# A change to a kernel

A Trainium2 kernel in Tile for eight cores. Each change is traced through the code before it is run; then its result is given, and at the end why.

## The inputs

From the reference program:

~~~python
kernel_name = 'mk_macaron_d1_jaxref_r8_b209a5'
~~~

The reference program's inputs, by name, type and shape, before any split over the cores:

~~~text
L0_attn_hidden_states: bfloat16 [4, 256, 256]
L0_attn_Wq: bfloat16 [256, 256]
L0_attn_Wk: bfloat16 [256, 256]
L0_attn_Wv: bfloat16 [256, 256]
L0_attn_Wo: bfloat16 [256, 256]
L0_attn_learnable_bias: bfloat16 [32, 128]
L0_attn_softmax_offset: bfloat16 [32]
L0_ffn_gate_w: bfloat16 [64, 256]
L0_ffn_w_gate: bfloat16 [64, 256, 176]
L0_ffn_w_up: bfloat16 [64, 256, 176]
L0_ffn_w_down: bfloat16 [64, 176, 256]
L0_ffn_sw_gate: bfloat16 [256, 352]
L0_ffn_sw_up: bfloat16 [256, 352]
L0_ffn_sw_down: bfloat16 [352, 256]
~~~

## The kernel

This version passes the check below. Parts that the changes do not touch are left out, as marked.

~~~python
import numpy as np
import ml_dtypes
import concourse.bass as bass
from concourse import mybir
BF = mybir.dt.bfloat16
F32 = mybir.dt.float32
FR = mybir.dt.float32r
# ... lines 8 to 13 stand in the diff
def input_shard_spec():
    return {
        "L0_ffn_w_gate": (ALL, None, None),
        "L0_ffn_w_up": (ALL, None, None),
# ... lines 18 to 22 left out
def _constants():
    bf = ml_dtypes.bfloat16
    t = np.arange(128)
    tri = (t[:, None] < t[None, :]).astype(np.float32) - BIG * np.eye(128, dtype=np.float32)
    ceo = np.broadcast_to((t[None, :] >= 64), (128, 128)).astype(np.float32)
    coe = np.broadcast_to((t[:, None] < 64), (128, 128)).astype(np.float32)
# ... lines 29 to 31 left out
    sel = np.zeros((64, 16, 128), np.float32)
# ... lines 33 to 35 left out
    sel = sel.reshape(64, 2048).astype(bf)
# ... lines 37 to 57 left out
    return cb, sel, cf, a2.reshape(8, 128, 2048).astype(bf), rope, tt.astype(bf)
def kernel(tc, ins, outs):
    nc = tc.nc
    groups = [list(range(8))]
    x_d, out = ins["L0_attn_hidden_states"], outs[0]
    cb_n, sel_n, cf_n, a2_n, rope_n, tt_n = _constants()
    cb_d, sel_d, cf_d = nc.inline_tensor(cb_n, "c_cb"), nc.inline_tensor(sel_n, "c_sel"), nc.inline_tensor(cf_n, "c_cf")
# ... lines 65 to 71 stand in the diff
            return pb.tile([128, 1024], F32, name="ps2")
        x_all = wp.tile([128, 8, 256], BF, name="x_all")
        xv = x_d.rearrange("b (q p) h -> p b q h", q=4)
        xt = x_all[:].rearrange("p (b two) h -> p b two h", two=2)
        gw = wp.tile([64, 256], BF, name="gw")
        cb = wp.tile([128, 898], BF, name="cb")
        cf = wp.tile([128, 149], F32, name="cf")
        nc.sync.dma_start(out=xt[0:64, :, 0, :], in_=xv[:, :, 0, :])
        nc.scalar.dma_start(out=gw[:], in_=ins["L0_ffn_gate_w"][:, :])
# ... lines 81 to 85 left out
        wz = wp.tile([128, 512], BF, name="wz")
        nc.vector.memset(wz[:], 0.0)
        def warm(n, rhs=None):
            t = ps2()
            rhs = wz[:] if rhs is None else rhs
            for i in range(n):
                nc.tensor.matmul(t[:, 0:rhs.free_size()], rhs[:, 0:128] if False else wz[:, 0:128], rhs, start=True, stop=True)
        warm(8)
        pid_s = nc.sync.snap(nc.sync.partition_id())
        pid_v = nc.vector.snap(nc.vector.partition_id())
        half_s = nc.sync.snap(pid_s % 2)
        oth_v = nc.vector.snap((pid_v // 2) * 2 + ((pid_v % 2) * -1 + 1))
# ... lines 98 to 113 stand in the diff
        nc.sync.dma_start(out=sel[:], in_=sel_d[:, :])
        swdb = wp.tile([88, 4, 256], BF, name="swdb")
        nc.sync.dma_start(out=swdb[:], in_=ins["L0_ffn_sw_down"].rearrange("(c p) i -> p c i", c=4))
# ... lines 117 to 131 stand in the diff
        nc.vector.tensor_scalar(out=gmean[:], in0=gsum[:], scalar1=1.0 / 256, scalar2=None, op0=OP.mult)
        gc = sp.tile([64, 256], F32, name="gc")
        nc.vector.tensor_scalar(out=gc[:], in0=gw[:], scalar1=gmean[:], scalar2=None, op0=OP.subtract)
        gch = sp.tile([64, 256], BF, name="gch")
        nc.vector.tensor_copy(out=gch[:], in_=gc[:])
        gcl = sp.tile([64, 256], BF, name="gcl")
        nc.vector.tensor_tensor(out=gcl[:], in0=gc[:], in1=gch[:], op=OP.subtract)
# ... lines 139 to 180 stand in the diff
        def layernorm(dst, src, tag):
            st = sp.tile([128, 6], F32, name="st" + tag)
            mv = sp.tile([128, 2], F32, name="mv" + tag)
            nc.vector.bn_stats(out=st[:], in_=src)
            nc.vector.bn_aggr(out=mv[:], in_=st[:])
# ... lines 186 to 192 stand in the diff
            pcv = pc[:, 0:64].rearrange("p (r e) -> p r e", r=8)
            pc4 = pc[:, 0:64].rearrange("p (b two e) -> p b two e", two=2, e=8)
            m4 = mown[:].rearrange("p (b two) e -> p b two e", two=2)
            mm = [(pcv, tri, mown[:]),
                  (pc4[:, :, 0, :], ceo, m4[:, :, 1, :]),
                  (pc4[:, :, 1, :], coe, m4[:, :, 0, :])]
            for s in range(1, 4):
                for h in range(2):
# ... lines 201 to 206 stand in the diff
            io = iota.rearrange("p (c e) -> p c e", e=8).unsqueeze(1)
            for q in range(4):
                D = sp.tile([128, 2, 32, 8], BF, name="D%s%d" % (tag, q), tag="D%d" % q)
                nc.vector.tensor_tensor(out=D[:], in0=pos[:, 2 * q:2 * q + 2, :].unsqueeze(2).broadcast_to([128, 2, 32, 8]),
# ... lines 211 to 246 stand in the diff
            for r in range(8):
# ... lines 248 to 253 stand in the diff
            nc.vector.tensor_copy(out=bTr[:, 0], in_=gxr[:, 0])
            nc.scalar.copy(out=bTr[:, 1], in_=gxr[:, 1])
            sl = None
            pl = ps()
            if first:
                psr = ps()
                for r in range(8):
# ... lines 261 to 266 stand in the diff
                sl = sp.tile([128, 2, 2], F32, name="sl")
                nc.vector.tensor_copy(out=sl[:], in_=ps4)
# ... lines 269 to 283 stand in the diff
                n = 0
                for hc in range(2):
                    for v in vs:
# ... lines 287 to 323 stand in the diff
            nc.vector.reduce_sum(wsl[:], pk[:], axis=AX.X)
            nc.vector.reciprocal(out=sm[:], in_=sm[:])
            nc.vector.tensor_tensor(out=wsl[:], in0=wsl[:], in1=sm[:], op=OP.mult)
            if first:
                nc.vector.tensor_tensor(out=wsl[:], in0=wsl[:], in1=hr[:, :, 1], op=OP.mult)
            ys = []
# ... lines 330 to 340 stand in the diff
                if first:
                    nc.vector.scalar_tensor_tensor(out=y[:, 256:512], in0=py[:, 0:256], scalar=wsl[:, k:k + 1], in1=y[:, 0:256], op0=OP.mult, op1=OP.subtract)
                ys.append(y)
            return ys
        def gather(srcs, width, tag):
            alls = [sp.tile([128, 8, width], BF, name="all%s%d" % (tag, i)) for i in range(len(srcs))]
            with tc.collective(replica_groups=groups, shared_outs=[a[:] for a in alls], sems=len(srcs)) as cc:
                incs = []
                for a, s_, sem in zip(alls, srcs, cc.sems):
                    incs.append(cc.remote_dma_broadcast_einops(a[:], s_, remote_sem=sem, repeat="R p f -> S p R f"))
# ... lines 351 to 379 stand in the diff
                for c in range(4):
                    nc.tensor.matmul(pcs[i], hsT[:, c, 128 * i:128 * i + 128], swd_[:, c, :], start=(c == 0), stop=False)
            for k in range(nk):
                for i in range(nt):
                    for r in range(8):
# ... lines 385 to 443 stand in the diff
        h1 = half_s * 128
        for o, dst, delta in (
            (0, bt0[0:64, :, 0:64, :], 0), (1, bt0[64:128, :, 0:64, :], h1 - 64),
            (0, bt0[0:64, :, 64:128, :], h1 * -1 + 192), (1, bt0[64:128, :, 64:128, :], 128),
            (0, bt1[0:64], 0), (1, bt1[64:128], h1 * -1 + 64),
# ... lines 449 to 466 stand in the diff
        xn1 = sp.tile([128, 2, 256], F32, name="xn1")
        pt = ps()
        pt3 = pt[:].rearrange("p (c s) -> p c s", c=2)
# ... lines 470 to 472 left out
        for i in range(2):
            nc.vector.scalar_tensor_tensor(out=x1[:, i, :], in0=pcA[i][:, 0:256], scalar=0.25, in1=xo[:, i, :], op0=OP.mult, op1=OP.add)
            layernorm(xn1[:, i, :], x1[:, i, :], "t%d" % i)
            for hc in range(2):
                nc.tensor.transpose(pt3[:, hc, 128 * i:128 * i + 128], xn1[:, i, 128 * hc:128 * hc + 128], identf)
            src = pt3[:, :, 128 * i:128 * i + 128].rearrange("p c (b t) -> p c b t", b=2)
            for hc in range(2):
                dh = kv(x1h[:])[:, hc, :, i, ::-1]
                nc.scalar.copy(out=dh, in_=src[:, hc])
                nc.vector.tensor_tensor(out=kv(x1l[:])[:, hc, :, i, ::-1], in0=src[:, hc], in1=dh, op=OP.subtract)
        cs_k = rope[:].rearrange("p (v t) -> p v t", v=2)
        cs_q = rope[:].rearrange("p (v b o t) -> p v b o t", v=2, b=2, o=2)[:, :, :, 0, ::-1]
        qsb = sp.tile([128, 2, 2, 2, 64], F32, name="qsb", bufs=1)
        qr = sp.tile([128, 2, 2, 64], F32, name="qr")
# ... lines 487 to 493 stand in the diff
                n = 0
                for xh in (x1h, x1l):
                    for hc in range(2):
                        nc.tensor.matmul(pq4[:, v], W[:, hc, 128 * dc:128 * dc + 128], kv(xh[:])[:, hc, :, 0, ::-1], start=(n == 0), stop=(n == 3))
                        n += 1
            pk_ = ps()
            pk3 = pk_[:].rearrange("p (v t) -> p v t", v=2)
            for v, W in enumerate((wT[:, 1], wR[:, 1])):
                n = 0
                for xh in (x1h, x1l):
                    for hc in range(2):
                        nc.tensor.matmul(pk3[:, v, :], W[:, hc, 128 * dc:128 * dc + 128], xh[:, hc, :], start=(n == 0), stop=(n == 3))
                        n += 1
            nc.vector.tensor_tensor(out=qsb[:, dc], in0=pq4, in1=cs_q, op=OP.mult)
            nc.vector.tensor_tensor(out=qr[:, dc], in0=qsb[:, dc, 0], in1=qsb[:, dc, 1], op=OP.add)
            nc.vector.tensor_tensor(out=qe[:, dc], in0=qr[:, dc].rearrange("p b t -> p (b t)").unsqueeze(2).broadcast_to([128, 128, 4]),
# ... lines 510 to 515 stand in the diff
            n = 0
            for xh in (x1h, x1l):
                for hc in range(2):
                    nc.tensor.matmul(pv3[:, k, :], xh[:, hc, 128 * k:128 * k + 128], wT[:, 2, hc, :], start=(n == 0), stop=(n == 3))
# ... lines 520 to 550 stand in the diff
        pta3 = pta[:, 0:256].rearrange("p (c s) -> p c s", c=2)
        aoT = sp.tile([128, 2, 128], FR, name="aoT")
        pw2 = ps()
        for dc in range(2):
            hh = slice(16 * dc, 16 * dc + 16)
            nc.vector.tensor_tensor(out=den[:, hh], in0=po3[dc][:, :, 8], in1=eoff[:, hh], op=OP.add)
            nc.vector.reciprocal(out=den[:, hh], in_=den[:, hh])
            nc.scalar.copy(out=ao[:, hh, :], in_=po3[dc][:, :, 9:17])
            nc.vector.tensor_tensor(out=ao[:, hh, :], in0=po3[dc][:, :, 0:8], in1=ao[:, hh, :], op=OP.add)
            nc.vector.tensor_tensor(out=ao[:, hh, :], in0=ao[:, hh, :], in1=den[:, hh].unsqueeze(2).broadcast_to([128, 16, 8]), op=OP.mult)
            nc.tensor.transpose(pta3[:, dc, :], ao[:, hh, :].rearrange("p h d -> p (h d)"), identf)
            nc.scalar.copy(out=aoT[:, dc], in_=pta3[:, dc])
            nc.tensor.matmul(pw2[:, 0:256], aoT[:, dc, :], woT[:, dc, :], start=(dc == 0), stop=(dc == 1))
        x2 = sp.tile([128, 256], F32, name="x2")
        nc.vector.tensor_tensor(out=x2[:], in0=x1[:, 0, :], in1=pw2[:, 0:256], op=OP.add)
        pk2 = sp.tile([128, 320], BF, name="pk2")
# ... lines 567 to 587 stand in the diff
        nc.vector.scalar_tensor_tensor(out=x3[:], in0=pcB[:, 0:256], scalar=0.25, in1=x2[:], op0=OP.mult, op1=OP.add)
        (oa,) = gather([x3[:]], 256, "o")
        ov = out.rearrange("b (q p) h -> p b q h", q=4)
        ot = oa[:].rearrange("p (b two) h -> p b two h", two=2)
# ... lines 592 to 595 left out
~~~

## The check

Each version is built for the chip and then run in the instruction-level simulator with its race detector on. The run must end, and the outputs must be finite and agree with the reference within bounds. A version can fail by a data race, a semaphore race, a deadlock, NaN or inf, wrong values, a read of memory that it has not written, or a refusal by the build. The simulator fills memory that was never written with NaN and refuses most reads of bytes that still belong to an earlier tile. Tile gives a tile its slot at its first write; tiles of one tag take their slots in the order in which the code first writes them, while other ready work may be reordered; a deadlock over slots is found when the kernel is built.

## Change 1, to the kernel above

~~~diff
--- before.py
+++ after.py
@@ -8,6 +8,7 @@
 AF = mybir.ActivationFunctionType
 OP = mybir.AluOpType
 AX = mybir.AxisListType
+ET = mybir.EngineType
 BIG = 2048.0
 NEG = -30000.0
 ALL = ("core_a", "core_b", "hbm")
@@ -65,7 +66,8 @@
     a2_d, rope_d, tt_d = nc.inline_tensor(a2_n, "c_a2"), nc.inline_tensor(rope_n, "c_rope"), nc.inline_tensor(tt_n, "c_tt")
     tbl = nc.dram_tensor("bias_tbl", [8, 512, 4], BF)
     with tc.sbuf_pool(name="w", bufs=1) as wp, tc.sbuf_pool(name="s", bufs=1) as sp, \
-            tc.psum_pool(name="pa", bufs=4) as pa, tc.psum_pool(name="pb", bufs=2) as pb:
+            tc.psum_pool(name="pa", bufs=4) as pa, tc.psum_pool(name="pb", bufs=2) as pb, \
+            tc.manual_schedule(engines={ET.PE, ET.DVE, ET.Activation, ET.Pool}):
         def ps():
             return pa.tile([128, 512], F32, name="ps")
         def ps2():
@@ -98,16 +100,18 @@
         ident, tri, ones, ceo, coe = (cb[:, 128 * i:128 * i + 128] for i in range(5))
         iota, comb = cb[:, 640:896], cb[:4, 896:898]
         identf, cvec, mask4, maske = cf[:, 0:128], cf[:, 128:129], cf[:, 129:133], cf[:, 133:149]
-        wgu = wp.tile([128, 2, 8, 352], BF, name="wgu")
+        lb = wp.tile([32, 128], BF, name="lb")
+        nc.sync.dma_start(out=lb[:], in_=ins["L0_attn_learnable_bias"][:, :])
+        nc.sync.dma_start(out=tbl[:, :, :], in_=tt_d[:, :, :])
+        wgu = wp.tile([128, 2, 8, 2, 176], BF, name="wgu")
+        for j, nm in enumerate(("L0_ffn_w_gate", "L0_ffn_w_up")):
+            nc.sync.dma_start(out=wgu[:, j].rearrange("p e c i -> p e (c i)"), in_=ins[nm].rearrange("e (p c) i -> p e (c i)", c=2))
         wd = wp.tile([88, 2, 8, 256], BF, name="wd")
-        for nm, o in (("L0_ffn_w_gate", 0), ("L0_ffn_w_up", 176)):
-            for hc in range(2):
-                nc.sync.dma_start(out=wgu[:, hc, :, o:o + 176], in_=ins[nm].rearrange("e (c p) i -> c p e i", c=2)[hc])
-        swb = wp.tile([128, 2, 704], BF, name="swb")
-        nc.sync.dma_start(out=swb[:, :, 0:352], in_=ins["L0_ffn_sw_gate"].rearrange("(c p) i -> p c i", c=2))
-        nc.sync.dma_start(out=swb[:, :, 352:704], in_=ins["L0_ffn_sw_up"].rearrange("(c p) i -> p c i", c=2))
         for ic in range(2):
             nc.sync.dma_start(out=wd[:, ic], in_=ins["L0_ffn_w_down"].rearrange("e (c p) h -> c p e h", c=2)[ic])
+        swb = wp.tile([128, 2, 2, 352], BF, name="swb")
+        nc.sync.dma_start(out=swb[:, 0], in_=ins["L0_ffn_sw_gate"].rearrange("(p c) i -> p c i", c=2))
+        nc.sync.dma_start(out=swb[:, 1], in_=ins["L0_ffn_sw_up"].rearrange("(p c) i -> p c i", c=2))
         a2 = wp.tile([128, 8, 256], BF, name="a2")
         nc.sync.dma_start(out=a2[:], in_=a2_d[bass.ds(pid_s, 1), :, :].rearrange("a p (r c) -> p (a r) c", r=8))
         sel = wp.tile([64, 2048], BF, name="sel")
@@ -117,15 +121,24 @@
         wqkvo = wp.tile([128, 4, 2, 256], BF, name="wqkvo")
         for i, nm in enumerate(("Wq", "Wk", "Wv", "Wo")):
             nc.sync.dma_start(out=wqkvo[:, i], in_=ins["L0_attn_" + nm].rearrange("(c p) i -> p c i", c=2))
-        lb = wp.tile([32, 128], BF, name="lb")
-        nc.sync.dma_start(out=lb[:], in_=ins["L0_attn_learnable_bias"][:, :])
-        nc.sync.dma_start(out=tbl[:, :, :], in_=tt_d[:, :, :])
         rope = wp.tile([128, 512], F32, name="rope")
         nc.sync.dma_start(out=rope[:], in_=rope_d[bass.ds(pid_s, 1), :, :].rearrange("a p c -> p (a c)"))
         offb = wp.tile([128, 32], BF, name="offb")
         nc.sync.dma_start(out=offb[:], in_=ins["L0_attn_softmax_offset"][None, :].broadcast_to([128, 32]))
         mhalf = wp.tile([128, 8], F32, name="mhalf")
         nc.gpsimd.memset(mhalf[:], -0.5)
+        bigt = wp.tile([128, 1], F32, name="bigt")
+        nc.gpsimd.memset(bigt[:], BIG)
+        pfs, pls = [], []
+        for j in range(3):
+            pf = wp.tile([128, 1024], F32, name="pf%d" % j)
+            pl_ = wp.tile([128, 1024], BF, name="pl%d" % j)
+            nc.gpsimd.memset(pf[:, 0:256], 0.0)
+            nc.gpsimd.memset(pl_[:, 0:256], 0.0)
+            pfs.append(pf)
+            pls.append(pl_)
+        va = wp.tile([128, 2, 32, 18], BF, name="va")
+        nc.gpsimd.memset(va[:, :, :, 8:9], 1.0)
         gsum = sp.tile([64, 1], F32, name="gsum")
         nc.vector.reduce_sum(gsum[:], gw[:], axis=AX.X)
         gmean = sp.tile([64, 1], F32, name="gmean")
@@ -139,42 +152,58 @@
         pg = pa.tile([128, 2, 3, 64], BF, name="ps")
         for hc in range(2):
             for j, src in enumerate((gch, gcl, gw)):
-                nc.tensor.transpose(pg[:, hc, j, :], src[:, 128 * hc:128 * hc + 128], ident[:64, :64])
+                nc.tensor.transpose(pg[:, hc, j, :], src[:, hc::2], ident[:64, :64])
         gwT = wp.tile([128, 2, 3, 64], BF, name="gwT")
         nc.vector.tensor_copy(out=gwT[:], in_=pg[:])
         gwTf = wp.tile([128, 2, 64], F32, name="gwTf")
         maskA = sp.tile([128, 8, 64], BF, name="maskA")
         top8 = sp.tile([128, 8, 8], F32, name="top8")
-        mvx = sp.tile([128, 8, 2], F32, name="mvx")
-        plog = ps()
-        plog3 = plog[:].rearrange("p (r e) -> p r e", r=8)
+        mvx = sp.tile([128, 4, 2], F32, name="mvx")
+        sx = sp.tile([128, 4], F32, name="sx")
+        vx = sp.tile([128, 4], F32, name="vx")
+        sv = sp.tile([128, 8, 2], F32, name="sv")
         xT = sp.tile([128, 2, 4, 2, 128], BF, name="xT")
-        def xstat(r):
+        sve = sv[:].rearrange("p (b two) v -> p two b v", two=2)
+        def xstat(b):
             st = sp.tile([128, 6], F32, name="stx", bufs=2)
-            nc.vector.bn_stats(out=st[:], in_=x_all[:, r, :])
-            nc.vector.bn_aggr(out=mvx[:, r, :], in_=st[:])
+            nc.vector.bn_stats(out=st[:], in_=x_all[:, 2 * b, :])
+            nc.vector.bn_aggr(out=mvx[:, b, :], in_=st[:])
         order = [[0, 2, 4, 6], [1, 3, 5, 7]]
         for q in range(2):
             pt = pa.tile([128, 4, 2, 128], BF, name="ps")
             for j, r in enumerate(order[q]):
                 for hc in range(2):
-                    nc.tensor.transpose(pt[:, j, hc, :], x_all[:, r, 128 * hc:128 * hc + 128], ident)
+                    nc.tensor.transpose(pt[:, j, hc, :], x_all[:, r, hc::2], ident)
             nc.scalar.copy(out=xT[:, q, 0:2], in_=pt[:, 0:2])
             nc.vector.tensor_copy(out=xT[:, q, 2:4], in_=pt[:, 2:4])
+        plb = pa.tile([128, 32], BF, name="ps")
+        nc.tensor.transpose(plb[:], lb[:], ident[:32, :32])
+        lbT = sp.tile([128, 32], BF, name="lbT")
+        nc.scalar.copy(out=lbT[:], in_=plb[:])
+        xstat(0)
+        plogs = [ps(), ps()]
+        plog3 = [p[:, 0:256].rearrange("p (r e) -> p r e", r=4) for p in plogs]
         for q in range(2):
-            plog = ps()
-            plog3 = plog[:, 0:256].rearrange("p (r e) -> p r e", r=4)
             for j, r in enumerate(order[q]):
                 n = 0
                 for hc in range(2):
                     for v in range(2):
-                        nc.tensor.matmul(plog3[:, j, :], xT[:, q, j, hc, :], gwT[:, hc, v, :], start=(n == 0), stop=(n == 3))
+                        nc.tensor.matmul(plog3[q][:, j, :], xT[:, q, j, hc, :], gwT[:, hc, v, :], start=(n == 0), stop=(n == 3))
                         n += 1
+        warm(7, xT[:, 1, 2:4].rearrange("p a b c -> p (a b c)"))
+        scr = sp.tile([128, 256], F32, name="scr", bufs=2)
+        for b in range(4):
+            nc.scalar.activation(out=scr[:], in_=x_all[:, 2 * b + 1, :], func=AF.Copy, accum_out=sx[:, b:b + 1])
+        nc.gpsimd.tensor_scalar(out=sve[:, 1, :, 0], in0=sx[:], scalar1=-1.0 / 256, scalar2=None, op0=OP.mult)
+        for b in range(4):
+            nc.scalar.activation(out=scr[:], in_=x_all[:, 2 * b + 1, :], func=AF.Square, bias=sv[:, 2 * b + 1, 0:1], accum_out=vx[:, b:b + 1])
+        nc.gpsimd.tensor_scalar(out=sve[:, 1, :, 1], in0=vx[:], scalar1=1.0 / 256, scalar2=1e-5, op0=OP.mult, op1=OP.add)
+        nc.gpsimd.tensor_tensor(out=sve[:, 1, :, 1], in0=sve[:, 1, :, 1], in1=mhalf[:, 0:4], op=OP.pow)
+        for q in range(2):
             for j, r in enumerate(order[q]):
-                nc.vector.max(out=top8[:, r, :], in_=plog3[:, j, :])
+                nc.vector.max(out=top8[:, r, :], in_=plog3[q][:, j, :])
             v2 = lambda t: t.rearrange("p (b two) e -> p b two e", two=2)[:, :, q, :]
-            nc.vector.tensor_tensor(out=v2(maskA[:]), in0=plog3, in1=v2(top8[:])[:, :, 5:6].broadcast_to([128, 4, 64]), op=OP.is_ge)
-        warm(6, xT[:, 1, 2:4].rearrange("p a b c -> p (a b c)"))
+            nc.vector.tensor_tensor(out=v2(maskA[:]), in0=plog3[q], in1=v2(top8[:])[:, :, 5:6].broadcast_to([128, 4, 64]), op=OP.is_ge)
         def rstd_into(dst, var, n):
             nc.gpsimd.tensor_scalar(out=dst, in0=var, scalar1=1e-5, scalar2=None, op0=OP.add)
             nc.gpsimd.tensor_tensor(out=dst, in0=dst, in1=mhalf[:, 0:n], op=OP.pow)
@@ -186,7 +215,7 @@
             rs = sp.tile([128, 1], F32, name="rs" + tag)
             rstd_into(rs[:], mv[:, 1:2], 1)
             nc.vector.tensor_scalar(out=dst, in0=src, scalar1=mv[:, 0:1], scalar2=rs[:], op0=OP.subtract, op1=OP.mult)
-        def dispatch(mask, tag):
+        def dispatch(mask, tag, fill=None):
             mown = sp.tile([128, 8, 8], BF, name="mown" + tag)
             nc.vector.tensor_copy(out=mown[:], in_=mask[:, :, bass.ds(pid_v * 8, 8)])
             pc = ps()
@@ -201,6 +230,8 @@
                     mm.append((pc4[:, s:4, :, :], ones, m4[:, 0:4 - s, h:h + 1, :].broadcast_to([128, 4 - s, 2, 8])))
             for i, (o, l, r) in enumerate(mm):
                 nc.tensor.matmul(o, l, r, start=(i == 0), stop=(i == len(mm) - 1), skip_group_check=True)
+            if fill is not None:
+                fill()
             pos = sp.tile([128, 8, 8], BF, name="pos" + tag)
             nc.vector.tensor_scalar(out=pos[:], in0=pcv, scalar1=BIG, scalar2=None, op0=OP.add)
             Ds = []
@@ -211,36 +242,38 @@
                                         in1=io.broadcast_to([128, 2, 32, 8]), op=OP.is_equal)
                 Ds.append(D)
             return Ds
-        def combine_onehot(mask, nt, tag):
+        def onehot_pos(mask, nt, tag):
             pc = ps()
             n = 128 * nt
             for r in range(8):
                 nc.tensor.matmul(pc[:64, 0:n], mask[:, r, :], a2[:, r, 0:n], start=(r == 0), stop=(r == 7))
             posT = sp.tile([64, 256], BF, name="posT" + tag, tag="posT")
-            nc.vector.tensor_scalar(out=posT[:, 0:n], in0=pc[:64, 0:n], scalar1=BIG, scalar2=None, op0=OP.add)
+            nc.scalar.activation(out=posT[:, 0:n], in_=pc[:64, 0:n], func=AF.Identity, bias=bigt[:64])
             OT = sp.tile([128, 16, n], BF, name="OT" + tag, tag="OT")
+            return posT, OT
+        def onehot_part(posT, OT, nt, j_, on_act):
+            n = 128 * nt
             per = 512 // n
-            for j_, s in enumerate(range(0, 16, per)):
-                po = ps()
-                for j in range(per):
-                    nc.tensor.matmul(po[:, j * n:j * n + n], sel[:, 128 * (s + j):128 * (s + j) + 128], posT[:, 0:n], start=True, stop=True)
-                src = po[:]
-                if j_ % 2 == 0:
-                    rp = sp.tile([128, 512], BF, name="rp", bufs=2)
-                    nc.scalar.copy(out=rp[:], in_=po[:])
-                    src = rp[:]
-                nc.vector.tensor_scalar(out=OT[:, s:s + per, :], in0=src.rearrange("p (a b) -> p a b", a=per), scalar1=cvec, scalar2=None, op0=OP.is_equal)
-            return OT
+            s = j_ * per
+            po = ps()
+            for j in range(per):
+                nc.tensor.matmul(po[:, j * n:j * n + n], sel[:, 128 * (s + j):128 * (s + j) + 128], posT[:, 0:n], start=True, stop=True)
+            src = po[:]
+            if on_act:
+                rp = sp.tile([128, 512], BF, name="rp", bufs=2)
+                nc.scalar.copy(out=rp[:], in_=po[:])
+                src = rp[:]
+            nc.vector.tensor_scalar(out=OT[:, s:s + per, :], in0=src.rearrange("p (a b) -> p a b", a=per), scalar1=cvec, scalar2=None, op0=OP.is_equal)
         cs = wp.tile([128, 2, 352], F32, name="cs")
         def colsums():
             for k in range(2):
                 pcs = ps()
                 for hc in range(2):
                     for e4 in range(4):
-                        nc.tensor.matmul(pcs[32 * e4:32 * e4 + 32, 0:352], ones[:, 0:32], wgu[:, hc, 4 * k + e4, :],
+                        nc.tensor.matmul(pcs[32 * e4:32 * e4 + 32, 0:352], ones[:, 0:32], wgu[:, :, 4 * k + e4, hc, :],
                                          start=(hc == 0), stop=(hc == 1), tile_position=(0, 32 * e4))
                 nc.scalar.copy(out=cs[:, k, :], in_=pcs[:, 0:352])
-        def experts(Ds, xsrc, stat, tag):
+        def experts(Ds, xsrc, stat, tag, fills):
             first = stat is not None
             gx = ps()
             gx3 = gx[:].rearrange("p (c s) -> p c s", c=2)
@@ -248,6 +281,7 @@
                 for hc in range(2):
                     nc.tensor.matmul(gx3[:, hc, :], xsrc(r, hc), Ds[r // 2][:, r % 2].rearrange("p c e -> p (c e)"),
                                      start=(r == 0 and hc == 0), stop=(r == 7), skip_group_check=True)
+            fills[0]()
             bT = sp.tile([128, 2, 256], BF, name="bT" + tag)
             gxr = gx3.rearrange("p h (c e) -> p h e c", e=8)
             bTr = bT[:].rearrange("p h (e c) -> p h e c", e=8)
@@ -261,6 +295,7 @@
                     nc.tensor.matmul(psr[:4, 0:256], stat[:, r, :], Ds[r // 2][:, r % 2].rearrange("p c e -> p (c e)"), start=(r == 0), stop=(r == 7))
                 slr = sp.tile([4, 256], BF, name="slr")
                 nc.scalar.copy(out=slr[:].rearrange("p (e c) -> p e c", e=8), in_=psr[:4, 0:256].rearrange("p (c e) -> p e c", e=8))
+                colsums()
                 ps4 = pl[:, 128:132].rearrange("p (k v) -> p k v", k=2)
                 for k in range(2):
                     nc.tensor.matmul(ps4[:, k, :], slr[:, 128 * k:128 * k + 128], comb, start=True, stop=True)
@@ -269,15 +304,15 @@
                 hr = sp.tile([128, 2, 2], F32, name="hr")
                 nc.vector.tensor_scalar(out=hr[:, :, 0], in0=sl[:, :, 1], scalar1=0.5, scalar2=None, op0=OP.mult)
                 nc.vector.tensor_tensor(out=hr[:, :, 1], in0=sl[:, :, 1], in1=sl[:, :, 1], op=OP.mult)
-            pgu = []
+            pgb = ps2()
+            pgu = [pgb[:, 0:352], pgb[:, 512:864]]
             for k in range(2):
-                pgk = ps()
-                pgu.append(pgk)
                 for hc in range(2):
                     for e4 in range(4):
                         e = 4 * k + e4
-                        nc.tensor.matmul(pgk[32 * e4:32 * e4 + 32, 0:352], bT[:, hc, 32 * e:32 * e + 32], wgu[:, hc, e, :],
+                        nc.tensor.matmul(pgu[k][32 * e4:32 * e4 + 32, :], bT[:, hc, 32 * e:32 * e + 32], wgu[:, :, e, hc, :],
                                          start=(hc == 0), stop=(hc == 1), tile_position=(0, 32 * e4))
+            fills[1]()
             pl3 = pl[:, 0:128].rearrange("p (k e) -> p k e", k=2)
             vs = (0, 1) if first else (2,)
             for k in range(2):
@@ -287,37 +322,52 @@
                         nc.tensor.matmul(pl3[:, k, :], bT[:, hc, 128 * k:128 * k + 128], gwT[:, hc, v, :], start=(n == 0), stop=(n == 2 * len(vs) - 1), skip_group_check=True)
                         n += 1
             hdt = F32 if first else BF
-            ph = pa.tile([128, 2, 2, 128], hdt, name="ps")
-            hT = [sp.tile([88, 2, 2, 128], BF, name="hTh" + tag)]
-            if first:
-                hT.append(sp.tile([88, 2, 2, 128], BF, name="hTl"))
+            hTs = []
+            th = [sp.tile([128, 176], F32, name="th%s%d" % (tag, k), tag="th%d" % k) for k in range(2)]
+            hid = [sp.tile([128, 176], hdt, name="hid%s%d" % (tag, k)) for k in range(2)]
+            gu = []
             for k in range(2):
-                th = sp.tile([128, 176], F32, name="th" + tag, bufs=2)
-                hid = sp.tile([128, 176], hdt, name="hid" + tag, bufs=2)
                 if first:
-                    tgu = sp.tile([128, 352], F32, name="tgu", bufs=2)
-                    for a_ in (0, 176):
-                        nc.vector.scalar_tensor_tensor(out=tgu[:, a_:a_ + 176], in0=cs[:, k, a_:a_ + 176], scalar=sl[:, k, 0:1], in1=pgu[k][:, a_:a_ + 176], op0=OP.mult, op1=OP.add)
-                    g_, u_ = tgu[:, 0:176], tgu[:, 176:352]
-                    nc.scalar.activation(out=th[:], in_=g_, func=AF.Tanh, scale=hr[:, k, 0:1])
+                    tgu = sp.tile([128, 352], F32, name="tgu%d" % k)
+                    gu.append((tgu[:, 0:176], tgu[:, 176:352]))
                 else:
-                    g_, u_ = pgu[k][:, 0:176], pgu[k][:, 176:352]
-                    nc.scalar.activation(out=th[:], in_=g_, func=AF.Tanh, scale=0.5)
-                nc.vector.scalar_tensor_tensor(out=th[:], in0=th[:], scalar=1.0, in1=g_, op0=OP.add, op1=OP.mult)
-                nc.vector.tensor_tensor(out=hid[:], in0=th[:], in1=u_, op=OP.mult)
+                    gu.append((pgu[k][:, 0:176], pgu[k][:, 176:352]))
+            def fix(k, j):
+                if first:
+                    nc.vector.scalar_tensor_tensor(out=gu[k][j], in0=cs[:, k, 176 * j:176 * j + 176], scalar=sl[:, k, 0:1], in1=pgu[k][:, 176 * j:176 * j + 176], op0=OP.mult, op1=OP.add)
+            def hidden(k):
+                nc.vector.scalar_tensor_tensor(out=th[k][:], in0=th[k][:], scalar=1.0, in1=gu[k][0], op0=OP.add, op1=OP.mult)
+                nc.vector.tensor_tensor(out=hid[k][:], in0=th[k][:], in1=gu[k][1], op=OP.mult)
+            def turn(k):
+                ph = pa.tile([128, 2, 128], hdt, name="ps")
                 for ic in range(2):
-                    nc.tensor.transpose(ph[:88, k, ic, :], hid[:, 88 * ic:88 * ic + 88], identf if first else ident)
-                nc.scalar.copy(out=hT[0][:, k], in_=ph[:88, k])
+                    nc.tensor.transpose(ph[:88, ic, :], hid[k][:, 88 * ic:88 * ic + 88], identf if first else ident)
+                hT = [sp.tile([88, 2, 128], BF, name="hTh%s%d" % (tag, k))]
+                nc.scalar.copy(out=hT[0][:], in_=ph[:88])
                 if first:
-                    nc.vector.tensor_tensor(out=hT[1][:, k], in0=ph[:88, k], in1=hT[0][:, k], op=OP.subtract)
+                    hT.append(sp.tile([88, 2, 128], BF, name="hTl%d" % k))
+                    nc.vector.tensor_tensor(out=hT[1][:], in0=ph[:88], in1=hT[0][:], op=OP.subtract)
+                hTs.append(hT)
+            fix(0, 0)
+            fix(1, 0)
+            for k in range(2):
+                nc.scalar.activation(out=th[k][:], in_=gu[k][0], func=AF.Tanh, scale=hr[:, k, 0:1] if first else 0.5)
+            fix(0, 1)
+            hidden(0)
+            fix(1, 1)
+            hidden(1)
+            turn(0)
             mx = sp.tile([128, 2], F32, name="mx" + tag)
             nc.vector.tensor_reduce(out=mx[:], in_=pl3, axis=AX.X, op=OP.max, negate=True)
             if first:
                 nc.vector.tensor_tensor(out=mx[:], in0=mx[:], in1=sl[:, :, 1], op=OP.mult)
+            fills[2]()
+            turn(1)
             ex = sp.tile([128, 2, 64], F32, name="ex" + tag)
             sm = sp.tile([128, 2], F32, name="sm" + tag)
             for k in range(2):
                 nc.scalar.activation(out=ex[:, k, :], in_=pl3[:, k, :], func=AF.Exp, bias=mx[:, k:k + 1], scale=sl[:, k, 1:2] if first else 1.0, accum_out=sm[:, k:k + 1])
+            fills[3]()
             pk = sp.tile([128, 2, 8], F32, name="pk" + tag)
             nc.vector.tensor_tensor(out=pk[:], in0=ex[:, :, bass.ds(pid_v * 8, 8)], in1=maske.rearrange("p (k e) -> p k e", k=2), op=OP.mult)
             wsl = sp.tile([128, 2], F32, name="wsl" + tag)
@@ -330,11 +380,11 @@
             for k in range(2):
                 py = ps()
                 n = 0
-                for b in hT:
+                for b in hTs[k]:
                     for ic in range(2):
                         for e4 in range(4):
-                            nc.tensor.matmul(py[32 * e4:32 * e4 + 32, 0:256], b[:, k, ic, 32 * e4:32 * e4 + 32], wd[:, ic, 4 * k + e4, :],
-                                             start=(n == 0), stop=(n == 2 * len(hT) - 1), tile_position=(0, 32 * e4))
+                            nc.tensor.matmul(py[32 * e4:32 * e4 + 32, 0:256], b[:, ic, 32 * e4:32 * e4 + 32], wd[:, ic, 4 * k + e4, :],
+                                             start=(n == 0), stop=(n == 2 * len(hTs[k]) - 1), tile_position=(0, 32 * e4))
                         n += 1
                 y = sp.tile([128, 512 if first else 256], BF, name="y%s%d" % (tag, k))
                 nc.scalar.activation(out=y[:, 0:256], in_=py[:, 0:256], func=AF.Copy, scale=wsl[:, k:k + 1])
@@ -351,29 +401,18 @@
                 for a, sem, inc in zip(alls, cc.sems, incs):
                     cc.wait_inc(sem, inc, acquire=[a[:]])
             return alls
-        def transpose_tokens(src, dt, tag):
-            pt = ps()
-            pt3 = pt[:, 0:256].rearrange("p (c s) -> p c s", c=2)
-            for hc in range(2):
-                nc.tensor.transpose(pt3[:, hc, :], src[:, 128 * hc:128 * hc + 128], identf)
-            o = sp.tile([128, 2, 128], dt, name="tT" + tag)
-            nc.scalar.copy(out=o[:], in_=pt3)
-            return o
-        def shared(xTs, n, dt, tag):
-            hs = sp.tile([88, 4, n], dt, name="hs" + tag, tag="hs")
-            for c in range(4):
-                pg_ = ps()
-                for j in range(2):
-                    i = 0
-                    for xT_ in xTs:
-                        for hc in range(2):
-                            nc.tensor.matmul(pg_[:88, j * n:j * n + n], swb[:, hc, 352 * j + 88 * c:352 * j + 88 * c + 88], xT_[:, hc, :], start=(i == 0), stop=(i == 2 * len(xTs) - 1))
-                            i += 1
-                th = sp.tile([88, 256], F32, name="sth", bufs=2)
-                nc.scalar.activation(out=th[:, 0:n], in_=pg_[:88, 0:n], func=AF.Tanh, scale=0.5)
-                nc.vector.scalar_tensor_tensor(out=th[:, 0:n], in0=th[:, 0:n], scalar=1.0, in1=pg_[:88, 0:n], op0=OP.add, op1=OP.mult)
-                nc.vector.tensor_tensor(out=hs[:, c, :], in0=th[:, 0:n], in1=pg_[:88, n:2 * n], op=OP.mult)
-            return hs
+        def shared_part(hs, xTs, n, c):
+            pg_ = ps()
+            for j in range(2):
+                i = 0
+                for xT_ in xTs:
+                    for hc in range(2):
+                        nc.tensor.matmul(pg_[:88, j * n:j * n + n], swb[:, j, hc, 88 * c:88 * c + 88], xT_[:, hc, :], start=(i == 0), stop=(i == 2 * len(xTs) - 1))
+                        i += 1
+            th = sp.tile([88, 256], F32, name="sth", bufs=2)
+            nc.scalar.activation(out=th[:, 0:n], in_=pg_[:88, 0:n], func=AF.Tanh, scale=0.5)
+            nc.vector.scalar_tensor_tensor(out=th[:, 0:n], in0=th[:, 0:n], scalar=1.0, in1=pg_[:88, 0:n], op0=OP.add, op1=OP.mult)
+            nc.vector.tensor_tensor(out=hs[:, c, :], in0=th[:, 0:n], in1=pg_[:88, n:2 * n], op=OP.mult)
         def combine(pcs, OTt, chunks, hsT, swd_, nt, nh):
             nk = len(chunks)
             for i in range(nt):
@@ -385,59 +424,68 @@
                         for v in range(nh):
                             nc.tensor.matmul(pcs[i], OTt[:, 2 * r + k, 128 * i:128 * i + 128], chunks[k][:, r, 256 * v:256 * v + 256],
                                              start=False, stop=(k == nk - 1 and r == 7 and v == nh - 1))
-        Da = dispatch(maskA[:], "a")
-        for r in range(8):
-            xstat(r)
-        sv = sp.tile([128, 8, 2], F32, name="sv")
-        nc.gpsimd.tensor_scalar(out=sv[:, :, 0], in0=mvx[:, :, 0], scalar1=-1.0, scalar2=None, op0=OP.mult)
-        rstd_into(sv[:, :, 1], mvx[:, :, 1], 8)
+        ya_t = [sp.tile([128, 8, 512], BF, name="ya%d" % k) for k in range(2)]
+        Da = dispatch(maskA[:], "a", lambda: xstat(1))
+        xstat(2)
+        xstat(3)
+        nc.gpsimd.tensor_scalar(out=sve[:, 0, :, 0], in0=mvx[:, :, 0], scalar1=-1.0, scalar2=None, op0=OP.mult)
+        rstd_into(sve[:, 0, :, 1], mvx[:, :, 1], 4)
         stat = sp.tile([128, 8, 4], BF, name="stat")
         nc.gpsimd.tensor_copy(out=stat[:, :, 0:2], in_=sv[:])
         nc.gpsimd.tensor_tensor(out=stat[:, :, 2:4], in0=sv[:], in1=stat[:, :, 0:2], op=OP.subtract)
+        nc.gpsimd.tensor_copy(out=gwTf[:], in_=gwT[:, :, 2, :])
         xo = sp.tile([128, 2, 256], BF, name="xo")
-        nc.vector.tensor_copy(out=xo[:, 0:1, :], in_=x_all[:, bass.ds(pid_v, 1), :])
-        nc.vector.tensor_copy(out=xo[:, 1:2, :], in_=x_all[:, bass.ds(oth_v, 1), :])
         so = sp.tile([128, 2, 2], F32, name="so")
-        nc.vector.tensor_copy(out=so[:, 0:1, :], in_=sv[:, bass.ds(pid_v, 1), :])
-        nc.vector.tensor_copy(out=so[:, 1:2, :], in_=sv[:, bass.ds(oth_v, 1), :])
         xn = sp.tile([128, 2, 256], F32, name="xn")
-        pxn = ps()
-        pxn3 = pxn[:].rearrange("p (c s) -> p c s", c=2)
-        for i in range(2):
-            nc.vector.tensor_scalar(out=xn[:, i, :], in0=xo[:, i, :], scalar1=so[:, i, 0:1], scalar2=so[:, i, 1:2], op0=OP.add, op1=OP.mult)
-            for hc in range(2):
-                nc.tensor.transpose(pxn3[:, hc, 128 * i:128 * i + 128], xn[:, i, 128 * hc:128 * hc + 128], identf)
         xnh = sp.tile([128, 2, 256], BF, name="xnh")
         xnl = sp.tile([128, 2, 256], BF, name="xnl")
-        nc.scalar.copy(out=xnh[:], in_=pxn3)
-        nc.vector.tensor_tensor(out=xnl[:], in0=pxn3, in1=xnh[:], op=OP.subtract)
-        hs = shared([xnh, xnl], 256, FR, "a")
-        colsums()
-        y = experts(Da, lambda r, hc: x_all[:, r, 128 * hc:128 * hc + 128], stat[:], "a")
-        ya = gather([t[:] for t in y], 512, "ya")
-        OT = combine_onehot(maskA[:], 2, "a")
-        swdr = wp.tile([88, 4, 256], FR, name="swdr")
-        nc.gpsimd.tensor_copy(out=swdr[:], in_=swdb[:])
-        nc.gpsimd.tensor_copy(out=gwTf[:], in_=gwT[:, :, 2, :])
-        wT = wp.tile([128, 3, 2, 256], BF, name="wT")
-        woT = wp.tile([128, 2, 256], FR, name="woT")
-        wR = wp.tile([128, 2, 2, 256], BF, name="wR")
-        for i in range(4):
-            pw = pa.tile([128, 2, 2, 128], BF, name="ps")
-            for ic in range(2):
-                for oc in range(2):
-                    nc.tensor.transpose(pw[:, ic, oc, :], wqkvo[:, i, oc, 128 * ic:128 * ic + 128], ident)
-            pwv = pw[:].rearrange("p a b c -> p a (b c)")
-            nc.scalar.copy(out=wT[:, i] if i < 3 else woT[:], in_=pwv)
-            if i < 2:
-                pr = wT[:, i].rearrange("p a (h two d) -> p a h two d", two=2, d=4)
-                wr = wR[:, i].rearrange("p a (h two d) -> p a h two d", two=2, d=4)
-                nc.gpsimd.tensor_scalar(out=wr[:, :, :, 0, :], in0=pr[:, :, :, 1, :], scalar1=-1.0, scalar2=None, op0=OP.mult)
-                nc.gpsimd.tensor_copy(out=wr[:, :, :, 1, :], in_=pr[:, :, :, 0, :])
-        plb = pa.tile([128, 32], BF, name="ps")
-        nc.tensor.transpose(plb[:], lb[:], ident[:32, :32])
-        lbT = sp.tile([128, 32], BF, name="lbT")
-        nc.scalar.copy(out=lbT[:], in_=plb[:])
+        hs = sp.tile([88, 4, 256], FR, name="hsa", tag="hs")
+        def own_tokens():
+            for i, who in enumerate((pid_v, oth_v)):
+                nc.vector.tensor_copy(out=xo[:, i:i + 1, :], in_=x_all[:, bass.ds(who, 1), :])
+                nc.vector.tensor_copy(out=so[:, i:i + 1, :], in_=sv[:, bass.ds(who, 1), :])
+        def xn_turn():
+            for i in range(2):
+                nc.vector.tensor_scalar(out=xn[:, i, :], in0=xo[:, i, :], scalar1=so[:, i, 0:1], scalar2=so[:, i, 1:2], op0=OP.add, op1=OP.mult)
+            pxn = ps()
+            pxn3 = pxn[:].rearrange("p (c s) -> p c s", c=2)
+            for i in range(2):
+                for hc in range(2):
+                    nc.tensor.transpose(pxn3[:, hc, 128 * i:128 * i + 128], xn[:, i, hc::2], identf)
+            nc.scalar.copy(out=xnh[:], in_=pxn3)
+            nc.vector.tensor_tensor(out=xnl[:], in0=pxn3, in1=xnh[:], op=OP.subtract)
+        sa = [xnh, xnl]
+        y = experts(Da, lambda r, hc: x_all[:, r, hc::2], stat[:], "a",
+                    [lambda: None, lambda: (own_tokens(), xn_turn()), lambda: shared_part(hs, sa, 256, 0), lambda: shared_part(hs, sa, 256, 1)])
+        with tc.collective(replica_groups=groups, shared_outs=[a[:] for a in ya_t], sems=2) as cc:
+            yi = [cc.remote_dma_broadcast_einops(a[:], s_[:], remote_sem=sem, repeat="R p f -> S p R f") for a, s_, sem in zip(ya_t, y, cc.sems)]
+            for c in (2, 3):
+                shared_part(hs, sa, 256, c)
+            posT, OT = onehot_pos(maskA[:], 2, "a")
+            swdr = wp.tile([88, 4, 256], FR, name="swdr")
+            nc.gpsimd.tensor_copy(out=swdr[:], in_=swdb[:])
+            for j_ in range(8):
+                onehot_part(posT, OT, 2, j_, j_ % 2 == 0)
+            wT = wp.tile([128, 3, 2, 256], BF, name="wT")
+            woT = wp.tile([128, 2, 256], FR, name="woT")
+            wR = wp.tile([128, 2, 2, 256], BF, name="wR")
+            for i in range(4):
+                pw = pa.tile([128, 2, 2, 128], BF, name="ps")
+                for ic in range(2):
+                    for oc in range(2):
+                        nc.tensor.transpose(pw[:, ic, oc, :], wqkvo[:, i, oc, 128 * ic:128 * ic + 128], ident)
+                pwv = pw[:].rearrange("p a b c -> p a (b c)")
+                nc.scalar.copy(out=wT[:, i] if i < 3 else woT[:], in_=pwv)
+                if i < 2:
+                    pr = wT[:, i].rearrange("p a (h two d) -> p a h two d", two=2, d=4)
+                    wr = wR[:, i].rearrange("p a (h two d) -> p a h two d", two=2, d=4)
+                    nc.gpsimd.tensor_scalar(out=wr[:, :, :, 0, :], in0=pr[:, :, :, 1, :], scalar1=-1.0, scalar2=None, op0=OP.mult)
+                    nc.gpsimd.tensor_copy(out=wr[:, :, :, 1, :], in_=pr[:, :, :, 0, :])
+            eoff = wp.tile([128, 32], F32, name="eoff")
+            nc.scalar.activation(out=eoff[:], in_=offb[:], func=AF.Exp)
+            for a, sem, inc in zip(ya_t, cc.sems, yi):
+                cc.wait_inc(sem, inc, acquire=[a[:]])
+        ya = ya_t
         nc.sync.dma_start(out=tbl[:, 256:384, :].rearrange("g d m -> d g m"), in_=lbT[:].rearrange("d (g m) -> d g m", m=4))
         bt0 = wp.tile([128, 8, 128, 4], BF, name="bt0")
         bt1 = wp.tile([128, 8, 64, 4], BF, name="bt1")
@@ -449,18 +497,6 @@
         ):
             src = bass.AP(tensor=tbl, offset=(delta + 193) * 4, ap=[[4, 64], [2048, 8], [1, 256]])
             nc.sync.dma_start(out=dst.rearrange("p g i m -> p g (i m)"), in_=src)
-        eoff = wp.tile([128, 32], F32, name="eoff")
-        nc.scalar.activation(out=eoff[:], in_=offb[:], func=AF.Exp)
-        pfs, pls = [], []
-        for j in range(3):
-            pf = wp.tile([128, 1024], F32, name="pf%d" % j)
-            pl_ = wp.tile([128, 1024], BF, name="pl%d" % j)
-            nc.gpsimd.memset(pf[:, 0:256], 0.0)
-            nc.gpsimd.memset(pl_[:, 0:256], 0.0)
-            pfs.append(pf)
-            pls.append(pl_)
-        va = wp.tile([128, 2, 32, 18], BF, name="va")
-        nc.gpsimd.memset(va[:, :, :, 8:9], 1.0)
         pcA = [ps(), ps()]
         combine([p[:, 0:256] for p in pcA], OT, ya, hs, swdr, 2, 2)
         x1 = sp.tile([128, 2, 256], F32, name="x1")
@@ -487,7 +523,7 @@
         qe = sp.tile([128, 2, 128, 4], FR, name="qe")
         ksb = sp.tile([128, 2, 256], F32, name="ksb")
         kT = sp.tile([128, 2, 256], FR, name="kT")
-        for dc in range(2):
+        def proj(dc):
             pq = ps()
             pq4 = pq[:, 0:256].rearrange("p (v b t) -> p v b t", v=2, b=2)
             for v, W in enumerate((wT[:, 0], wR[:, 0])):
@@ -510,6 +546,38 @@
                                     in1=mask4.unsqueeze(1).broadcast_to([128, 128, 4]), op=OP.mult)
             nc.vector.tensor_tensor(out=ksb[:], in0=pk3, in1=cs_k, op=OP.mult)
             nc.vector.tensor_tensor(out=kT[:, dc, :], in0=ksb[:, 0, :], in1=ksb[:, 1, :], op=OP.add)
+        ss = {}
+        def bias(u):
+            ss[u] = s = ps2()
+            nc.tensor.matmul(s[:, 512:1024], ident, bt0[:, u].rearrange("p i m -> p (i m)"), start=True, stop=False)
+            nc.tensor.matmul(s[:, 256:512], ident, bt1[:, u].rearrange("p i m -> p (i m)"), start=True, stop=False)
+        def scores(u):
+            s, dc, g = ss[u], u // 4, u % 4
+            rows = slice(32 * g, 32 * g + 32)
+            qf = qe[rows, dc].rearrange("p i m -> p (i m)")
+            nc.tensor.matmul(s[:, 512:1024], kT[rows, dc, 0:128], qf, start=False, stop=True, tile_position=(32 * g, 0))
+            nc.tensor.matmul(s[:, 256:512], kT[rows, dc, 128:256], qf[:, 256:512], start=False, stop=True, tile_position=(32 * g, 0))
+            pf, pl_ = pfs[u % 3], pls[u % 3]
+            nc.scalar.activation(out=pf[:, 256:1024], in_=s[:, 256:1024], func=AF.Exp)
+        def split(u):
+            pf, pl_ = pfs[u % 3], pls[u % 3]
+            hi = pf[:].bitcast(BF).rearrange("p (c two) -> p c two", two=2)[:, :, 1]
+            nc.vector.tensor_tensor(out=pl_[:, 256:1024], in0=pf[:, 256:1024], in1=hi[:, 256:1024], op=OP.subtract)
+        def values(u):
+            dc, g = u // 4, u % 4
+            pf, pl_ = pfs[u % 3], pls[u % 3]
+            hi = pf[:].bitcast(BF).rearrange("p (c two) -> p c two", two=2)[:, :, 1]
+            hi4 = hi.rearrange("p (k i m) -> p k i m", k=2, m=4)
+            lo4 = pl_[:].rearrange("p (k i m) -> p k i m", k=2, m=4)
+            for m in range(4):
+                h = u * 4 + m
+                o = po3[dc][:, 4 * g + m, :]
+                for k in range(2):
+                    nc.tensor.matmul(o[:, 0:17], hi4[:, 1 - k, :, m], va[:, k, h, 0:17], start=(g + m + k == 0), stop=False, skip_group_check=True)
+                    nc.tensor.matmul(o[:, 0:9], lo4[:, 1 - k, :, m], va[:, k, h, 0:9], start=False, stop=(g == 3 and m == 3 and k == 1), skip_group_check=True)
+        proj(0)
+        bias(0)
+        bias(1)
         pv = ps()
         pv3 = pv[:].rearrange("p (k d) -> p k d", k=2)
         for k in range(2):
@@ -520,31 +588,21 @@
                     n += 1
         pv4 = pv3.rearrange("p k (h d) -> p k h d", d=8)
         nc.scalar.copy(out=va[:, :, :, 0:8], in_=pv4)
+        scores(0)
         nc.vector.tensor_tensor(out=va[:, :, :, 9:17], in0=pv4, in1=va[:, :, :, 0:8], op=OP.subtract)
+        scores(1)
+        split(0)
         pos_ = [ps(), ps()]
         po3 = [p[:, 0:288].rearrange("p (h c) -> p h c", c=18) for p in pos_]
         for u in range(8):
-            dc, g = u // 4, u % 4
-            gg = 4 * dc + g
-            s = ps2()
-            rows = slice(32 * g, 32 * g + 32)
-            qf = qe[rows, dc].rearrange("p i m -> p (i m)")
-            nc.tensor.matmul(s[:, 512:1024], ident, bt0[:, gg].rearrange("p i m -> p (i m)"), start=True, stop=False)
-            nc.tensor.matmul(s[:, 256:512], ident, bt1[:, gg].rearrange("p i m -> p (i m)"), start=True, stop=False)
-            nc.tensor.matmul(s[:, 512:1024], kT[rows, dc, 0:128], qf, start=False, stop=True, tile_position=(32 * g, 0))
-            nc.tensor.matmul(s[:, 256:512], kT[rows, dc, 128:256], qf[:, 256:512], start=False, stop=True, tile_position=(32 * g, 0))
-            pf, pl_ = pfs[u % 3], pls[u % 3]
-            nc.scalar.activation(out=pf[:, 256:1024], in_=s[:, 256:1024], func=AF.Exp)
-            hi = pf[:].bitcast(BF).rearrange("p (c two) -> p c two", two=2)[:, :, 1]
-            nc.vector.tensor_tensor(out=pl_[:, 256:1024], in0=pf[:, 256:1024], in1=hi[:, 256:1024], op=OP.subtract)
-            hi4 = hi.rearrange("p (k i m) -> p k i m", k=2, m=4)
-            lo4 = pl_[:].rearrange("p (k i m) -> p k i m", k=2, m=4)
-            for m in range(4):
-                h = gg * 4 + m
-                o = po3[dc][:, 4 * g + m, :]
-                for k in range(2):
-                    nc.tensor.matmul(o[:, 0:17], hi4[:, 1 - k, :, m], va[:, k, h, 0:17], start=(g + m + k == 0), stop=False, skip_group_check=True)
-                    nc.tensor.matmul(o[:, 0:9], lo4[:, 1 - k, :, m], va[:, k, h, 0:9], start=False, stop=(g == 3 and m == 3 and k == 1), skip_group_check=True)
+            if u + 2 < 8:
+                bias(u + 2)
+                scores(u + 2)
+            if u == 0:
+                proj(1)
+            if u + 1 < 8:
+                split(u + 1)
+            values(u)
         den = sp.tile([128, 32], F32, name="den")
         ao = sp.tile([128, 32, 8], F32, name="ao")
         pta = ps()
@@ -567,21 +625,34 @@
         xn2 = sp.tile([128, 256], F32, name="xn2")
         layernorm(xn2[:], x2[:], "u")
         nc.gpsimd.tensor_copy(out=pk2[:, 0:256], in_=xn2[:])
-        x2T = transpose_tokens(xn2, F32, "u")
+        ptu = ps()
+        ptu3 = ptu[:, 0:256].rearrange("p (c s) -> p c s", c=2)
+        for hc in range(2):
+            nc.tensor.transpose(ptu3[:, hc, :], xn2[:, hc::2], identf)
+        x2T = sp.tile([128, 2, 128], F32, name="x2T")
+        nc.scalar.copy(out=x2T[:], in_=ptu3)
         pl2 = ps()
         for hc in range(2):
             nc.tensor.matmul(pl2[:, 0:64], x2T[:, hc, :], gwTf[:, hc, :], start=(hc == 0), stop=(hc == 1))
         t8 = sp.tile([128, 8], F32, name="t8")
         nc.vector.max(out=t8[:], in_=pl2[:, 0:64])
         nc.vector.tensor_scalar(out=pk2[:, 256:320], in0=pl2[:, 0:64], scalar1=t8[:, 5:6], scalar2=None, op0=OP.is_ge)
-        (xa,) = gather([pk2[:]], 320, "x2")
         x2Tb = sp.tile([128, 2, 128], BF, name="x2Tb")
         nc.scalar.copy(out=x2Tb[:], in_=x2T[:])
-        hs2 = shared([x2Tb], 128, BF, "b")
-        Db = dispatch(xa[:, :, 256:320], "b")
-        y2 = experts(Db, lambda r, hc: xa[:, r, 128 * hc:128 * hc + 128], None, "b")
+        hs2 = sp.tile([88, 4, 128], BF, name="hs2")
+        for c in range(4):
+            shared_part(hs2, [x2Tb], 128, c)
+        warm(10, x2Tb[:].rearrange("p a b -> p (a b)"))
+        (xa,) = gather([pk2[:]], 320, "x2")
+        maskB = xa[:, :, 256:320]
+        hold = {}
+        Db = dispatch(maskB, "b", lambda: hold.update(o=onehot_pos(maskB, 1, "b")))
+        posT2, OT2 = hold["o"]
+        y2 = experts(Db, lambda r, hc: xa[:, r, hc:256:2], None, "b",
+                     [lambda: None, lambda: onehot_part(posT2, OT2, 1, 0, True), lambda: onehot_part(posT2, OT2, 1, 1, True), lambda: onehot_part(posT2, OT2, 1, 2, False)])
+        onehot_part(posT2, OT2, 1, 3, False)
+        warm(6, y2[1][:])
         yb = gather([t[:] for t in y2], 256, "yb")
-        OT2 = combine_onehot(xa[:, :, 256:320], 1, "b")
         pcB = ps()
         combine([pcB[:, 0:256]], OT2, yb, hs2, swdb, 1, 1)
         x3 = sp.tile([128, 256], BF, name="x3")
~~~

### Trace

1. Hunks in order.
 - `ET` alias; `tc.manual_schedule` on PE, DVE, Activation, Pool.
 - Loads reordered: `wgu` becomes [128,2,8,2,176], `swb` [128,2,2,352], with rows split `(p c)`.
 - Pool memsets moved up; `bigt` is new.
 - Router: transposes use `hc::2`; `plb`/`lbT` move up; `plogs` holds two `ps` banks; odd-row statistics move to ACT and Pool.
 - `dispatch` gains `fill`. `combine_onehot` splits into `onehot_pos` and `onehot_part`.
 - `experts` takes `fills`, uses `pgb` from `ps2`, and splits hidden/transpose work per k.
 - `shared` becomes `shared_part`.
 - Main flow: new `ya_t` tiles, and a hand-written collective with compute inside it.
 - Attention becomes `proj`, `bias`, `scores`, `split`, `values`.
 - Second FFN: `hs2`, `ptu`, extra `warm` calls, one-hot parts in fills.

2. Does the interleaved contraction stay consistent? `wgu` takes `"e (p c) i -> p e (c i)"`, so partition p, index c holds row 2p+c. `x_all[:, r, hc::2]`, `src[:, hc::2]`, `xn[:, i, hc::2]`, `xn2[:, hc::2]` and `xa[:, r, hc:256:2]` each put element 2p+hc on partition p, 128 elements each. `swb` uses the same split. `wd` and `wqkvo` keep `(c p)`, with users still cutting contiguous blocks. Values agree. `wgu[:, :, e, hc, :]` is 2x176 = 352 elements, gate then up, matching `cs[:, k, 176*j...]`.

3. Are all rows of `sv` written before being read? Even rows: `mvx[:, b, :]` from `x_all[:, 2*b, :]` for b = 0..3, then `sve[:, 0, ...]`. Odd rows: `accum_out=sx[:, b:b+1]`, scaled by -1/256 into `sve[:, 1, :, 0]`, used as `bias=sv[:, 2*b+1, 0:1]` for Square, then /256 + 1e-5 and `pow` -0.5. All eight rows precede `stat` and `own_tokens()`. `mhalf` and `bigt` are memset earlier. `scr` is written eight times by ACT and never read.

4. Can fixed engine order starve `ps` (4 banks)? In `experts` "a": `gx` is read into `bT`; `psr` is read by `slr`; two `pcs` are each read by the copy into `cs`; `pl` gets its first write at `ps4` and lives until the Exp. Between those come `pxn`, `ph`, `pg_`, `ph`, each with its readers ahead of the next allocation in program order. The last trip, the `py` loop, comes after `pl` is done. `ps` holds.

5. `pgb` is 4 KiB, two banks; `pgb[:, 0:352]` lies in the first and `pgb[:, 512:864]` in the second. Each matmul output stays in one bank, as the Trainium skill's PSUM page requires (one output at most one 2 KiB bank). The `warm` tiles have no reader, so they free after their last matmul.

6. Attention slots. `bias(0)`, `bias(1)` take both `ps2` slots. At u=0, `bias(2)` needs `ss[0]`, whose last reader is the Exp in `scores(0)`, already issued. `scores(3)` at u=1 rewrites `pfs[0]`; `values(0)` ran at u=0. At u=2, `scores(4)` needs dc=1, written by `proj(1)` at u=0. At u=7 no bias or split remains. At the tail `pos_` (2), `pta` and `pw2` make four `ps`. This part is ordered.

7. `posT`/`OT` are shared by tag between "a" and "b"; "a"'s last readers (one-hot matmuls, `combine`) precede "b"'s first writes. `th0`/`th1` likewise. `onehot_part` covers 8x2 = 16 and 4x4 = 16 blocks.

8. New tile names: does any collide? In pool `sp`, bufs=1, the diff adds `ya_t = [sp.tile([128, 8, 512], BF, name="ya%d" % k) for k in range(2)]`, i.e. "ya0", "ya1". In `experts`, `y = sp.tile([128, 512 if first else 256], BF, name="y%s%d" % (tag, k))` with tag "a" also gives "ya0", "ya1". Neither passes `tag=`.

9. Is the name the tag? Differently shaped tiles `pg`, `pt`, `pw` are all created with `name="ps"` in `pa`, whose four slots they rotate through with `ps()`; `pa` and `pb` already fill eight banks at 4x1 + 2x2. So a bare `name` acts as the tag. The old gather used "allya0", distinct from "ya0". The "b" side still does: "allyb0" against "yb0". So only tag "a" collides.

10. Run the slot. "ya0" has one slot sized to 8x512x2 = 8192 bytes per partition. The `ya_t` calls come first but take no slot. The first write under "ya0" is the activation `nc.scalar.activation(out=y[:, 0:256], ...)`, so y[0] holds the slot. Next, `cc.remote_dma_broadcast_einops(a[:], s_[:], ...)` reads `s_` = y[0] and fills `a` = ya_t[0], which needs the same slot. y[0] is released only after all its accessors, and this broadcast is one of them. The broadcast therefore needs a slot that only its own completion frees. "ya1" repeats it.

11. Could another slot order escape? If entering the collective with `shared_outs` claims ya_t[0], that claim still precedes the read of y[0], so it waits on a read behind it. If ya_t[0] held the slot first, y[0] could not be written before `combine` finished reading `ya`, which needs y[0]. Every order is a cycle. Overlap of the two tiles is not possible, since a slot passes on only at release; no silent race replaces the cycle.

12. Other operands: `AF.Identity` with a [64,1] bias reading PSUM is legal for ScalarE; Pool touches only SBUF tiles; DVE ops take at most one PSUM tensor. Nothing here fails before the build's slot assignment.

13. Weighing: data layout, statistics and PSUM rotation hold. The tag collision on "ya0"/"ya1" is certain on every schedule and is met while slots are assigned at build. The forecast is a slot deadlock.

Verdict before the run: it deadlocks (chance of passing: 5 in 100).

### Result

The version deadlocked.

~~~text
concourse.bass_interp.DeadlockException: Deadlock detected!
Tile ya0_300 (needed by I-554, InstRemoteDMABroadcastHostgenTriggerAnt from kernel.py::460) is waiting for a slot of tag 'ya0' (without tag= or offset=, a tile's tag is its name) of pool 's' (bufs=1); all of that tag's slots are held by ya0_530.
Tile ya1_301 (needed by I-554, InstRemoteDMABroadcastHostgenTriggerAnt from kernel.py::460) is waiting for a slot of tag 'ya1' (without tag= or offset=, a tile's tag is its name) of pool 's' (bufs=1); all of that tag's slots are held by ya1_550.
If the tiles on a line above must be live at the same time, raise bufs= for their tag or give some of them another tag.
Core 0, ins I-555, InstRegisterAlu from kernel.py::460 deadlocked waiting for instruction I-554, InstRemoteDMABroadcastHostgenTriggerAnt from kernel.py::460 to start in instruction I-555
Core 0, ins I-556, InstRemoteDMABroadcastHostgenTriggerAnt from kernel.py::461 deadlocked waiting for instruction I-554, InstRemoteDMABroadcastHostgenTriggerAnt from kernel.py::460 to complete in instruction I-556
Core 0, ins I-556, InstRemoteDMABroadcastHostgenTriggerAnt from kernel.py::461 deadlocked waiting for instruction I-555, InstRegisterAlu from kernel.py::460 to start in instruction I-556
Core 0, ins I-557, InstRemoteDMABroadcastHostgenTriggerAnt from kernel.py::461 deadlocked waiting for instruction I-556, InstRemoteDMABroadcastHostgenTriggerAnt from kernel.py::461 to start in instruction I-557
Core 0, ins I-597, InstTensorCopy from kernel.py::466 deadlocked waiting for instruction I-557, InstRemoteDMABroadcastHostgenTriggerAnt from kernel.py::461 to start in instruction I-597
Core 0, ins I-647, InstTensorScalarPtr from kernel.py::482 deadlocked waiting for instruction I-597, InstTensorCopy from kernel.py::466 to start in instruction I-647
Core 0, ins I-648, InstTensorCopy from kernel.py::483 deadlocked waiting for instruction I-647, InstTensorScalarPtr from kernel.py::482 to start in instruction I-648
[cut]
~~~

## Trying a fix

Steps 8 to 10 found this. The needed ya0_300 and ya1_301 are the `ya_t` receivers; the holders ya0_530 and ya1_550 are the `y` tiles that broadcast I-554 belongs behind. The receivers need tags of their own; `allya%d`, the old gather's names, supplies them, and nothing else printed collides.

~~~diff
--- before.py
+++ after.py
@@ -425,5 +425,5 @@
                             nc.tensor.matmul(pcs[i], OTt[:, 2 * r + k, 128 * i:128 * i + 128], chunks[k][:, r, 256 * v:256 * v + 256],
                                              start=False, stop=(k == nk - 1 and r == 7 and v == nh - 1))
-        ya_t = [sp.tile([128, 8, 512], BF, name="ya%d" % k) for k in range(2)]
+        ya_t = [sp.tile([128, 8, 512], BF, name="allya%d" % k) for k in range(2)]
         Da = dispatch(maskA[:], "a", lambda: xstat(1))
         xstat(2)
~~~

Each receiver now has a slot apart from the source it is filled from, so the cycle is gone. The two `y` slots shrink to 1024 bytes per partition beside two of 8192: 2048 bytes more than the failing version, as in the original kernel. The risk is a second fault hidden by the first, in the fixed engine order or the computation placed inside the collective; the PSUM rotation recounts well, so a pass is likelier. Chance of passing: 80 in 100.

The patched version passed the check.

The pass confirms the cause: once the receivers have tags of their own, the cycle is gone, and no second fault showed in the simulator; the patched version was not run on a chip. The patch cures the fault for the check and keeps the whole change, giving up only 2048 bytes per partition. The name of `y` in `experts` was another place to mend.

## Why change 1 failed

The deciding rule is stated by the message: without `tag=` or `offset=`, a tile's tag is its name. With `bufs=1` a tag has one slot, so a source and its receiver under one tag cannot both be live. Before the change the receivers came from `gather`, whose "all%s%d" kept them apart from the "y%s%d" of `experts`.

On a chip. The build stops while the instructions are being ordered, so no program exists and nothing reaches a chip.

The trace in hindsight. The forecast was right, for the right cause. Steps 8 to 11 decided it: the name collision, the name acting as tag, and a claim on a slot whose holder is released only after the send has read it. Step 9 inferred the rule from the `ps` tiles; the message states it outright.

Step 10 is wrong that each broadcast itself needs the slot that only its own completion frees. In the message a single trigger, I-554 from line 460, waits for both slots at once, and I-556 and I-557 from line 461 queue behind it. Counted from the hunk header `+424`, line 460 is `with tc.collective(...)` and line 461 the list of broadcasts. This is the first case of step 11: entering the collective claims both receivers, and the sends that must read `y` before its slots are released wait behind that claim.

Recounted: 8x512x2 = 8192 bytes per partition for each `ya_t` tile; 4x1 + 2x2 = 8 PSUM banks; 2x176 = 352 columns; 8x2 = 16 and 4x4 = 16 one-hot blocks.

The patched version passes with only a name changed, so in the simulator the layout, the odd-row statistics, the PSUM rotation and the attention pipeline of steps 2 to 7, and the operands of step 12, brought no failure.

To carry over. When a change creates a tile under a formatted name in a `bufs=1` pool, expand every formatted name in that pool, helpers included: two equal names without `tag=`, `offset=` or a `bufs=` of their own share one slot, and a transfer from one to the other can never start.
